# A change to a kernel

A Trainium2 kernel in raw Bass for eight cores. Each change is traced through the code before it is run; then its result is given, and at the end why.

## The inputs

From the reference program:

~~~python
kernel_name = 'mk_prb_d1_jaxref_1024_598236'
def setup_inputs(seed: int = 0):
    np.random.seed(seed)
    _w = jnp.asarray
    def _L0_attn_setup():
        import jax, jax.numpy as jnp
        import numpy as np
        D = 1024
        key = jax.random.key(seed)
        ks = jax.random.split(key, 7)
        s = D ** (-0.5)
        return {'x': jax.random.normal(ks[0], (8, 2048, D), dtype=jnp.float32), 'Wq': jax.random.normal(ks[1], (D, D), dtype=jnp.float32) * s, 'bq': jax.random.normal(ks[2], (D,), dtype=jnp.float32) * 0.01, 'Wk': jax.random.normal(ks[3], (D, D), dtype=jnp.float32) * s, 'bk': jax.random.normal(ks[4], (D,), dtype=jnp.float32) * 0.01, 'Wv': jax.random.normal(ks[5], (D, D), dtype=jnp.float32) * s, 'bv': jax.random.normal(ks[6], (D,), dtype=jnp.float32) * 0.01}
    _L0_attn_in = _L0_attn_setup()
    def _L0_ffn_setup():
        import jax, jax.numpy as jnp
        import numpy as np
        B, S, H, E = (2, 8192, 1024, 8)
        SCALE = 0.5
        key = jax.random.key(seed)
        k1, k2 = jax.random.split(key)
        x = jax.random.normal(k1, (B, S, H), dtype=jnp.float32)
        gate_w = jax.random.normal(k2, (E, H), dtype=jnp.float32) * 0.02
        coeff = SCALE * (1.0 + 0.05 * jnp.arange(E, dtype=jnp.float32))
        expert_w = coeff[:, None, None] * jnp.eye(H, dtype=jnp.float32)
        return {'x': x, 'gate_w': gate_w, 'expert_w': expert_w}
    _L0_ffn_in = _L0_ffn_setup()
    _d = {
        "L0_attn_x": _L0_attn_in["x"],
        "L0_attn_Wq": _L0_attn_in["Wq"],
        "L0_attn_bq": _L0_attn_in["bq"],
        "L0_attn_Wk": _L0_attn_in["Wk"],
        "L0_attn_bk": _L0_attn_in["bk"],
        "L0_attn_Wv": _L0_attn_in["Wv"],
        "L0_attn_bv": _L0_attn_in["bv"],
        "L0_ffn_gate_w": _L0_ffn_in["gate_w"],
        "L0_ffn_expert_w": _L0_ffn_in["expert_w"],
    }
    _x0 = _d["L0_attn_x"]
    _d["L0_attn_x"] = jax.random.normal(jax.random.fold_in(jax.random.key(seed), 1), (8, 4096, 1024), dtype=_x0.dtype)
    del _x0
    return _d
~~~

## The kernel

This version passes the check below. Parts that the changes do not touch are left out, as marked.

~~~python
import contextlib
import numpy as np
import ml_dtypes
import concourse.bass as bass
import concourse.mybir as mybir
from concourse.bass_utils import run_bass_kernel_spmd
F32 = mybir.dt.float32
BF16 = mybir.dt.bfloat16
U32 = mybir.dt.uint32
U8 = mybir.dt.uint8
Act = mybir.ActivationFunctionType
Alu = mybir.AluOpType
AX = mybir.AxisListType.X
S = 4096
D = 1024
E = 8
NT = S // 128
NB = S // 256
NP = 16 * NB
LEAD = 20
NX = 39
C0 = 144
G0 = -6
R0 = 134
CST = [1e-5, 0.0]
def half(n):
    return 2 * C0 + (11 * n) // 2
def units_before(c):
    return min(5 * NT, max(0, (c - G0) * 7 // 6))
T_AT = {half(n): n for n in range(NX)}
H0_AT = {half(n) + 2: n for n in range(NX)}
H1_AT = {half(n) + 4: n for n in range(NX)}
BASE_AT = {c + 1: u // 5 for c in range(G0, NP)
           for u in range(units_before(c), units_before(c + 1)) if u % 5 == 4}
LAST = max(NP, half(NX - 1) // 2 + 6)
def sub_step(b, k):
    return 16 * b + (-3, -2, -1)[k] if k < 3 else 16 * b + 2 * k - 5
SUB_AT = {sub_step(b, k): 8 * b + k for b in range(NB) for k in range(8)}
def build_nc():
    nc = bass.Bass("TRN2", target_bir_lowering=False, dynamic_dma_scratch_size=4096)
    def ext(name, shape, dt=F32):
        return nc.dram_tensor(name, shape, dt, kind="ExternalInput").ap()
    x_h = ext("x", [S, D])
    wq_h = ext("wq", [D, D])
    wk_h = ext("wk", [D, D])
    wv_h = ext("wvT", [D, D])
    ew_h = ext("ewp", [E * 256, 4096])
    gw_h = ext("gwb", [128, E * D])
    bqc_h = ext("bqc", [128, 8])
    bkc_h = ext("bkc", [128, 8])
    bvb_h = ext("bvb", [128, D])
    cst_h = ext("cst", [128, 8])
    idm_h = ext("idm", [128, 128])
    idmb_h = ext("idmb", [128, 128], BF16)
    rc_h = ext("rc", [128, 288])
    tri_h = ext("tri", [128, 256], BF16)
    zb_h = ext("zb", [128, D], BF16)
    zf_h = ext("zf", [128, D])
    out_h = nc.dram_tensor("out", [S + 128, D], F32, kind="ExternalOutput").ap()
    s_Q = nc.dram_tensor("s_Q", [NB, 128, 2048], BF16, kind="Internal").ap()
    s_xnb = nc.dram_tensor("s_xnb", [S + 128, D], BF16, kind="Internal").ap()
    s_W = nc.dram_tensor("s_W", [E * 256, 4096], BF16, kind="Internal").ap()
    base = 4224
    RB = base + 131072
    def at(name, shape, dt, off):
        return nc.alloc_sbuf_tensor_at(name, shape, dt, offset=off)
    V = at("V", [128, NT * D], BF16, base)
    xnT = at("xnT", [128, NT * D], BF16, base + 65536)
    ring = at("ring", [128, LEAD * 512], F32, RB)
    Qb = at("Qb", [128, 2 * 2048], BF16, RB + 40960)
    run = at("run", [128, 512], F32, RB + 49152)
    acc = at("acc", [128, 512], F32, RB + 51200)
    stag = at("stag", [128, 2 * D], F32, RB + 53248)
    ZB = RB + 61440
# ... lines 75 to 92 left out
    ohr = at("ohr", [128, 256], BF16, ZB + 2944)
    cpr = at("cpr", [128, 512], F32, ZB + 3456)
    Fr = at("Fr", [128, 256], F32, ZB + 5504)
    exr = at("exr", [128, 256], F32, ZB + 6528)
    r8 = at("r8", [128, 40], F32, ZB + 7552)
    cmr = at("cmr", [128, 256], F32, ZB + 7712)
    ofr = at("ofr", [128, 256], F32, ZB + 8736)
    posr = at("posr", [128, 32], F32, ZB + 9760)
    ttr = at("ttr", [128, 32], F32, ZB + 9888)
    rr = at("rr", [128, 32], F32, ZB + 10016)
    t39 = at("t39", [128, 4 * 39 + 4], F32, ZB + 10144)
    T1r = at("T1r", [128, 32 * 39], BF16, ZB + 10784)
    Bvr = at("Bvr", [128, 32 * 78], BF16, ZB + 13280)
    Ar = at("Ar", [128, 32 * 128], BF16, ZB + 18272)
    We = at("We", [128, 8 * D], BF16, ZB)
    xg = at("xg", [128, 2 * D], BF16, ZB + 16384)
    xgT = at("xgT", [128, D], BF16, ZB + 20480)
    ye = at("ye", [128, D], F32, ZB + 22528)
    SB = ZB + 28672
    ident = at("ident", [128, 128], F32, SB)
    identb = at("identb", [128, 128], BF16, SB + 512)
    logit = at("logit", [128, 256], F32, SB + 768)
    mv = at("mv", [128, 64], F32, SB + 1792)
    cq = at("cq", [128, 32], F32, SB + 1792)
# ... lines 117 to 119 left out
    rs1 = at("rs1", [128, 32], F32, SB + 2432)
    perm = at("perm", [128, 39], U32, SB + 2048)
    widx = at("widx", [128, 78], U32, SB + 2208)
    cst = at("cst_s", [128, 8], F32, SB + 2560)
    vb = at("vb", [128, 9], F32, SB + 2592)
    bqc = at("bqc_s", [128, 8], F32, SB + 2656)
    bkc = at("bkc_s", [128, 8], F32, SB + 2688)
# ... lines 127 to 129 left out
    linv = at("linv", [128, 2], F32, SB + 2816)
# ... lines 131 to 138 left out
    EPS, ZERO = cst[:, 0:1], cst[:, 1:2]
    nc.const_aps.register(F32, 0.0, ZERO)
    nc.const_aps.register(F32, 1e-5, EPS)
    def slot(j):
        o = 512 * (j % LEAD)
        return ring[:, o:o + 512]
    def ptile(c, t, q):
        o = 1024 * (c % LEAD) + 256 * t + 128 * q
        return ringP[:, o:o + 128]
    with contextlib.ExitStack() as es:
        def sem(name):
            return es.enter_context(nc.semaphore(name))
        pO = [es.enter_context(nc.psum_tensor(f"pO{q}", [128, D], F32)) for q in range(2)]
        pS = es.enter_context(nc.psum_tensor("pS", [128, D], F32))
        pM = es.enter_context(nc.psum_tensor("pM", [128, 512], F32))
        pE = es.enter_context(nc.psum_tensor("pE", [128, 512], F32))
        pMb = pM[:].bitcast(BF16)
        pEb = pE[:].bitcast(BF16)
        ld_c = sem("ld_c")
        ld_id = sem("ld_id")
        ld_bv = sem("ld_bv")
        ld_z = sem("ld_z")
        ld_x = [sem(f"ld_x{p}") for p in range(6)]
        ld_wv = [sem(f"ld_wv{p}") for p in range(8)]
        ld_wqk = sem("ld_wqk")
        v_pre = sem("v_pre")
        v_stat = sem("v_stat")
        a_rstd = sem("a_rstd")
        p_nmr = sem("p_nmr")
        a_xnb = sem("a_xnb")
        st_xnb = [sem(f"st_xnb{p}") for p in range(5)]
        t_tp = sem("t_tp")
# ... lines 171 to 180 left out
        a_Q = sem("a_Q")
# ... lines 182 to 201 left out
        a_P = sem("a_P")
        t_PV = sem("t_PV")
        p_add = sem("p_add")
        p_sum = sem("p_sum")
        p_fold = sem("p_fold")
        t_l = sem("t_l")
        v_l = sem("v_l")
        a_O = sem("a_O")
        v_O = sem("v_O")
        st_out = sem("st_out")
        cw = sem("cw")
        ld_rc = sem("ld_rc")
        v_oh = sem("v_oh")
        t_cnt = sem("t_cnt")
        v_inv = sem("v_inv")
        t_inv = sem("t_inv")
        v_perm = sem("v_perm")
        ld_w = [sem(f"ld_w{h}") for h in range(2)]
        ld_xg = [sem(f"ld_xg{p}") for p in range(2)]
        t_xT = sem("t_xT")
        a_xT = sem("a_xT")
        t_H = sem("t_H")
        a_y = sem("a_y")
        st_y = sem("st_y")
        blk = es.enter_context(nc.Block("main"))
        @blk.sync
        def _(sy):
            def load_x(i):
                p = i % 6
                sy.dma_start(xin[:, p * D:(p + 1) * D],
                             x_h[i * 128:(i + 1) * 128, :]).then_inc(ld_x[p], 16)
            for i in range(3):
                load_x(i)
            sy.dma_start(bvb[:], bvb_h).then_inc(ld_bv, 16)
            for i in range(3, 6):
                load_x(i)
            for i in range(NT):
                sy.wait_ge(a_xnb, i + 1)
                if i + 6 < NT:
                    load_x(i + 6)
                p = i % 5
                sy.dma_start(s_xnb[i * 128:(i + 1) * 128, :],
                             xnb[:, p * D:(p + 1) * D]).then_inc(st_xnb[p], 16)
            sy.wait_ge(v_V, NT)
            sy.wait_ge(t_uB, 1)
            for p in range(5):
                sy.wait_ge(st_xnb[p], 16 * ((NT + 4 - p) // 5))
            for k, e in ((3, 0), (1, 1), (2, 2)):
                sy.dma_start(G1[:, k * D:(k + 1) * D],
                             gw_h[:, e * D:(e + 1) * D]).then_inc(ld_g1, 16)
            for i in range(NT):
                p = i % 3
                if i >= 3:
                    sy.wait_ge(v_pd, i - 2)
                sy.dma_start(px1[:, p * D:(p + 1) * D],
                             x_h[i * 128:(i + 1) * 128, :]).then_inc(ld_px[p], 16)
            sy.dma_start(s_xnb[S:S + 128, :], zb_h).then_inc(ld_z, 16)
            sy.dma_start(out_h[S:S + 128, :], zf_h).then_inc(ld_z, 16)
            sy.wait_ge(v_pd, NT)
            sy.dma_start(px[:, D:2 * D], gw_h[:, 0:D]).then_inc(ld_g2, 16)
            for k in range(5):
                sy.dma_start(G2[:, k * D:(k + 1) * D],
                             gw_h[:, (k + 3) * D:(k + 4) * D]).then_inc(ld_g2, 16)
            def load_rx(i):
                p = i % 2
                if i >= 2:
                    sy.wait_ge(st_base[p], 16 * (i // 2))
                sy.dma_start(px[:, p * D:(p + 1) * D],
                             x_h[i * 128:(i + 1) * 128, :]).then_inc(ld_rx[p], 16)
            load_rx(0)
            sy.wait_ge(v_g2, 1)
            load_rx(1)
            for i in range(NT):
                p = i % 2
                sy.wait_ge(a_base, i + 1)
                sy.dma_start(out_h[i * 128:(i + 1) * 128, :],
                             px[:, p * D:(p + 1) * D]).then_inc(st_base[p], 16)
                if i + 2 < NT:
                    load_rx(i + 2)
            sy.wait_ge(v_rd, NT)
            sy.dma_start(rc[:], rc_h).then_inc(ld_rc, 16)
            sy.dma_start(tri[:], tri_h).then_inc(ld_rc, 16)
            sy.wait_ge(ld_z, 32)
        @blk.gpsimd
        def _(g):
            def load_wqk(n):
                wt, wh = (Wq, wq_h) if n < 8 else (Wk, wk_h)
                k = n % 8
                g.dma_start(wt[:, k * D:(k + 1) * D],
                            wh[k * 128:(k + 1) * 128, :]).then_inc(ld_wqk, 16)
            g.wait_ge(ld_x[0], 16)
            for k in range(8):
                g.dma_start(Wv[:, k * D:(k + 1) * D],
                            wv_h[k * 128:(k + 1) * 128, :]).then_inc(ld_wv[k], 16)
            for k in range(NT // 2):
                g.wait_ge(a_rstd, k + 1)
                g.tensor_tensor(nmr[:, 2 * k:2 * k + 2], nmean[:, 2 * k:2 * k + 2],
                                rstd[:, 2 * k:2 * k + 2], op=Alu.mult).then_inc(p_nmr, 1)
                if k == 1:
                    load_wqk(15)
                if k >= 1:
                    load_wqk(k - 1)
            g.tensor_scalar(rs1[:], rstd[:], 1.0, 1.0, op0=Alu.mult,
                            op1=Alu.add).then_inc(p_rs1, 1)
            def cast_w(n):
                r = slice(64 * n, 64 * n + 64)
                g.dma_start(s_W[r, :].rearrange("r (k f) -> (r k) f", f=D),
                            ew_h[r, :].rearrange("r (k f) -> (r k) f", f=D)
                            ).then_inc(cw, 16)
            adds = 0
            def psum(G):
# ... lines 313 to 316 left out
                if G % 8 == 0:
                    if G >= 8:
                        g.wait_ge(t_l, G // 8)
                    g.tensor_tensor(acc[:], P0, P1, op=Alu.add).then_inc(p_sum, 1)
                else:
                    g.wait_ge(p_sum, G)
                    g.tensor_tensor(acc[:], acc[:], P0, op=Alu.add).then_inc(p_add, 1)
                    adds += 1
                    g.wait_ge(p_add, adds)
                    g.tensor_tensor(acc[:], acc[:], P1, op=Alu.add).then_inc(p_sum, 1)
                if G % 8 == 7:
                    g.wait_ge(p_sum, G + 1)
                    g.tensor_tensor(acc[:, 0:256], acc[:, 0:256], acc[:, 256:512],
                                    op=Alu.add).then_inc(p_fold, 1)
            added = 0
            scattered = 0
            def add_out(b, q):
                g.wait_ge(st_y, 16 * scattered) if scattered else None
                src = stag[:, q * D:(q + 1) * D]
                i = 2 * b + q
                g.dma_start(out_h[i * 128:(i + 1) * 128, :], src,
                            accum_op=Alu.add).then_inc(st_out, 16)
            def gather_w(n, h):
                if n >= 1:
                    g.wait_ge(t_H, 2 * (n - 1) + h + 1)
                g.indirect_dma_start(
                    We[:, h * 4096:(h + 1) * 4096], None,
                    s_W, bass.IndirectOffsetOnAxis(widx[:, 2 * n + h:2 * n + h + 1], 0)
                ).then_inc(ld_w[h], 16)
            def gather_x(n):
                if n >= 2:
                    g.wait_ge(t_xT, n - 1)
                g.indirect_dma_start(
                    xg[:, (n % 2) * D:(n % 2 + 1) * D], None,
                    s_xnb, bass.IndirectOffsetOnAxis(perm[:, n:n + 1], 0)
                ).then_inc(ld_xg[n % 2], 16)
            for c in range(-LEAD, LAST + 1):
                G = (c + 3) // 2
                if c % 2 == 1 and 0 <= G < 8 * NB and G % 8 > 1:
                    psum(G)
                if c % 16 == 15 and 0 <= (c + 1) // 2 < 8 * NB:
                    psum((c + 1) // 2)
                if c % 16 == 0 and 0 <= c < NP:
                    psum(c // 2 + 1)
                n = (c - G0) // 4
                if (c - G0) % 4 == 0 and 0 <= n < 32:
                    cast_w(n)
                if c == R0 + 8:
# ... lines 365 to 367 left out
                    g.wait_ge(ld_z, 32)
                    gather_x(0)
                    g.wait_ge(v_perm, 2)
                    g.wait_ge(cw, 16 * 32)
                    gather_w(0, 0)
                    gather_w(0, 1)
                    gather_x(1)
                    for p in range(2):
                        g.wait_ge(st_base[p], 16 * 16)
                for h in (2 * c - 2, 2 * c - 1):
                    if h in T_AT and T_AT[h] + 2 < NX:
                        gather_x(T_AT[h] + 2)
                    if h in H0_AT and H0_AT[h] + 1 < NX:
                        gather_w(H0_AT[h] + 1, 0)
                    if h in H1_AT:
                        n = H1_AT[h]
                        if n + 1 < NX:
                            gather_w(n + 1, 1)
                        g.wait_ge(a_y, 2 * n + 2)
                        g.wait_ge(st_out, 16 * added)
                        g.indirect_dma_start(
                            out_h, bass.IndirectOffsetOnAxis(perm[:, n:n + 1], 0),
                            ye[:], None, compute_op=Alu.add).then_inc(st_y, 16)
                        scattered += 1
                if c % 16 == 0 and 16 <= c <= NP:
                    b = c // 16 - 1
                    for p in range(2):
                        g.wait_ge(st_base[p], 16 * (b + 1))
                    g.wait_ge(a_O, b + 1)
                    add_out(b, 0)
                    g.wait_ge(v_O, b + 1)
                    add_out(b, 1)
                    added += 2
            g.wait_ge(st_out, 32 * NB)
            g.wait_ge(st_y, 16 * NX)
        @blk.vector
        def _(v):
            v.memset(one_f[:], 1.0)
            v.memset(logit[:], 0.0)
            def stat(k):
                for a in range(2):
                    i = 2 * k + a
                    p = i % 6
                    v.wait_ge(ld_x[p], 16 * (i // 6 + 1))
                    if i >= 4:
                        v.drain()
                    for h in range(2):
                        o = (i % 4) * 12 + 6 * h
                        v.bn_stats(st6[:, o:o + 6],
                                   xin[:, p * D + h * 512:p * D + (h + 1) * 512])
                v.drain()
                for a in range(2):
                    i = 2 * k + a
                    o = (i % 4) * 12
                    v.bn_aggr(mv[:, 2 * i:2 * i + 2], st6[:, o:o + 12])
                v.drain()
                mvk = mv[:, 4 * k:4 * k + 4].rearrange("p (i m) -> p i m", m=2)
                v.tensor_scalar(nmean[:, 2 * k:2 * k + 2], mvk[:, :, 0], -1.0, None,
                                op0=Alu.mult).then_inc(v_stat, 1)
            for k in range(3):
                stat(k)
            v.wait_ge(ld_c, 64)
            v.tensor_copy(bqb[:], bqc[:])
            v.tensor_copy(bkB[:].rearrange("p (c m) -> p c m", c=8),
                          bkc[:].unsqueeze(2).to_broadcast([128, 8, 128])).then_inc(v_pre, 1)
            v.wait_ge(ld_bv, 16)
            pV = [pO[0], pO[1], pS]
            for i in range(NT):
                v.wait_ge(t_V, i + 1)
                v.tensor_tensor(V[:, i * D:(i + 1) * D], pV[i % 3][:], bvb[:],
                                op=Alu.add).then_inc(v_V, 1)
                if i % 2 == 0 and i + 7 < NT:
                    stat((i + 6) // 2)
            v.wait_ge(t_uB, 1)
# ... lines 442 to 447 left out
            def unit(xt, row, i, out):
                v.drain()
                v.scalar_tensor_tensor(dump[:], xt, nmean[:, i:i + 1], row,
                                       op0=Alu.add, op1=Alu.mult, accum_out=out)
# ... lines 452 to 467 left out
            def diff2():
                v.wait_ge(ld_g2, 96)
                for k in range(5):
                    op = v.tensor_tensor(G2[:, k * D:(k + 1) * D], G2[:, k * D:(k + 1) * D],
                                         px[:, D:2 * D], op=Alu.subtract)
                op.then_inc(v_g2, 1)
            def unit2(u):
                i, r = divmod(u, 5)
                p = i % 2
                if r == 0:
                    v.wait_ge(ld_rx[p], 16 * (i // 2 + 1))
                unit(px[:, p * D:(p + 1) * D], G2[:, r * D:(r + 1) * D], i,
                     logit[:, 8 * i + 3 + r:8 * i + 4 + r])
                if r == 4:
                    v.drain()
                    v.sem_inc(v_rd, 1)
            def runmax(j):
# ... lines 485 to 492 left out
                else:
                    v.drain()
                    v.tensor_tensor(run[:], run[:], ps, op=Alu.max).then_inc(v_max, 1)
                if k == 15:
                    v.drain()
                    v.tensor_tensor(run[:, 0:256], run[:, 0:256], run[:, 256:512],
                                    op=Alu.max).then_inc(v_fold, 1)
            def rowmax(b):
                v.wait_ge(t_mT, b + 1)
                v.tensor_reduce(mx[:], pM[:, 0:256].rearrange("p (q k) -> p q k", q=2),
                                axis=AX, op=Alu.max)
                v.drain()
                v.tensor_tensor(mx[:], mx[:], cq[:, 2 * b:2 * b + 2], op=Alu.add)
                v.drain()
                v.tensor_tensor(mx[:], mx[:], cq[:, 2 * b:2 * b + 2],
                                op=Alu.subtract).then_inc(v_mx, 1)
            def sub(G):
                if G % 8 == 0:
                    v.wait_ge(t_mB, G // 8 + 1)
                o = 512 * ((2 * G) % LEAD)
                s4 = ring[:, o:o + 1024].rearrange("p (t q) -> p t q", t=4)
                v.tensor_tensor(s4, s4, pM[:, 256:512].unsqueeze(1).to_broadcast([128, 4, 256]),
                                op=Alu.subtract).then_inc(v_sub, 1)
# ... lines 516 to 530 left out
            def mid(ap, n):
                return ap.unsqueeze(1).to_broadcast([128, n, ap.shape[1]])
            def last(ap, n):
                return ap.unsqueeze(2).to_broadcast([128, ap.shape[1], n])
            def route(k):
# ... lines 536 to 593 left out
                if k == 7:
# ... lines 595 to 609 left out
                    v.drain()
                    v.tensor_reduce(et, ge, axis=AX, op=Alu.add)
                    v.drain()
                    v.tensor_scalar(et, et, 7.0, 256.0, op0=Alu.min, op1=Alu.mult)
                    v.drain()
                    w3 = widx[:].rearrange("p (t h) -> p t h", h=2)
                    v.tensor_scalar(w3[:, :, 0], et, P2, None, op0=Alu.add)
                    v.tensor_scalar(w3[:, :, 1], et, P2, 1.0, op0=Alu.add, op1=Alu.add)
                    v.drain()
                    v.sem_inc(v_perm, 1)
            for c in range(-LEAD, LAST + 1):
                if c % 16 == 14 and 0 <= c < NP:
                    v.wait_ge(t_l, c // 16 + 1)
                    v.reciprocal(linv[:], pM[:, 0:2]).then_inc(v_l, 1)
                if c % 16 == 15 and 0 <= c < NP:
                    b = c // 16
                    v.wait_ge(t_PV, c + 1)
                    if b >= 1:
                        v.wait_ge(st_out, 32 * b)
                    v.drain()
                    v.tensor_scalar(stag[:, D:2 * D], pO[1][:], linv[:, 1:2], None,
                                    op0=Alu.mult).then_inc(v_O, 1)
                first = c in SUB_AT and SUB_AT[c] % 8 == 0
                if c in SUB_AT and not first:
                    sub(SUB_AT[c])
                if c + LEAD < NP:
                    runmax(c + LEAD)
                if c == G0 - 2:
                    diff2()
                for u in range(units_before(c), units_before(c + 1)):
                    unit2(u)
                if 0 <= c - R0 < 8:
                    route(c - R0)
                if (c + 4) % 16 == 0 and 0 <= (c + 4) // 16 < NB:
                    rowmax((c + 4) // 16)
                if first:
                    sub(SUB_AT[c])
        @blk.scalar
        def _(a):
            a.dma_start(identb[:], idmb_h).then_inc(ld_c, 16)
            a.dma_start(cst[:], cst_h).then_inc(ld_c, 16)
            a.dma_start(bqc[:], bqc_h).then_inc(ld_c, 16)
            a.dma_start(bkc[:], bkc_h).then_inc(ld_c, 16)
            a.dma_start(ident[:], idm_h).then_inc(ld_id, 16)
            a.wait_ge(ld_c, 64)
            def small(k):
                a.wait_ge(v_stat, k + 1)
                mvk = mv[:, 4 * k:4 * k + 4].rearrange("p (i m) -> p i m", m=2)
                if k:
                    a.drain()
                a.activation(lnv[:], mvk[:, :, 1], Act.Ln, bias=EPS, scale=1.0)
                a.drain()
                a.activation(rstd[:, 2 * k:2 * k + 2], lnv[:], Act.Exp, bias=ZERO,
                             scale=-0.5).then_inc(a_rstd, 1)
            def norm(i):
                if i % 2 == 0:
                    a.wait_ge(p_nmr, i // 2 + 1)
                if i >= 5:
                    a.wait_ge(t_tp, i - 4)
                    a.wait_ge(st_xnb[i % 5], 16 * (i // 5))
                a.activation(xnb[:, (i % 5) * D:(i % 5 + 1) * D],
                             xin[:, (i % 6) * D:(i % 6 + 1) * D], Act.Identity,
                             bias=nmr[:, i:i + 1], scale=rstd[:, i:i + 1]
                             ).then_inc(a_xnb, 1)
# ... lines 674 to 679 left out
            for i in range(NT):
                a.wait_ge(t_tp, i + 1)
                a.copy(xnT[:, i * D:(i + 1) * D], tpb[i % 2][:]).then_inc(a_xnT, 1)
                if i % 2 == 0 and 2 + i // 2 < NT // 2:
                    small(2 + i // 2)
# ... lines 685 to 687 left out
            for c in range(8):
                a.wait_ge(t_M, c + 1)
                a.copy(Mt[:, c * D:(c + 1) * D], pX[c % 3][:]).then_inc(a_M, 1)
            bank = [pO[0][:, 0:512], pO[0][:, 512:D], pO[1][:, 0:512], pO[1][:, 512:D],
                    pS[:, 0:512], pS[:, 512:D]]
            a.wait_ge(v_vb, 1)
            for k in range(64):
# ... lines 695 to 703 left out
                a.activation(dst, bank[k % 6].rearrange("p (a q) -> p a q", a=2),
                             Act.Identity, bias=vb[:, j:j + 1], scale=1.0).then_inc(a_Q, 1)
                if j == 7 and gq >= 1:
                    a.wait_ge(a_Q, k + 1)
                    for h in range(2):
                        a.dma_start(s_Q[2 * gq + h],
# ... lines 710 to 713 left out
            def evict_x(n):
                a.wait_ge(t_xT, n + 1)
                if n >= 1:
                    a.wait_ge(t_H, 2 * n)
                a.copy(xgT[:], pEb[:]).then_inc(a_xT, 1)
            def evict_y(n, h):
                a.wait_ge(t_H, 2 * n + h + 1)
                if n >= 1 and h == 0:
                    a.wait_ge(st_y, 16 * n)
                a.copy(ye[:, h * 512:(h + 1) * 512], pE[:]).then_inc(a_y, 1)
            def evict_job(h):
                if h in T_AT:
                    evict_x(T_AT[h])
                if h in H0_AT:
                    evict_y(H0_AT[h], 0)
                if h in H1_AT:
                    evict_y(H1_AT[h], 1)
            for c in range(-LEAD, LAST + 1):
                if c % 16 == 15 and 0 <= c < NP:
                    b = c // 16
                    a.wait_ge(v_l, b + 1)
                    a.wait_ge(t_PV, c + 1)
                    if b >= 1:
                        a.wait_ge(st_out, 32 * b)
                    a.activation(stag[:, 0:D], pO[0][:], Act.Copy, bias=0.0,
                                 scale=linv[:, 0:1]).then_inc(a_O, 1)
                evict_job(2 * c)
                j = c + LEAD
                if j < NP:
                    a.wait_ge(t_S, j + 1)
                    if c >= 0:
                        a.wait_ge(p_sum, c // 2 + 1)
                    if j == 8:
                        a.wait_ge(st_Q[1], 32 * 4)
                        a.wait_ge(st_Q[0], 32 * 3)
                    a.copy(slot(j), pS[:, (j % 2) * 512:(j % 2 + 1) * 512]).then_inc(a_S, 1)
                    if j % 16 == 15 and j // 16 + 2 < NB:
                        b = j // 16 + 2
                        a.dma_start(Qb[:, (b % 2) * 2048:(b % 2 + 1) * 2048],
                                    s_Q[b]).then_inc(ld_Qb[b % 2], 16)
                if c - 1 in SUB_AT:
                    G = SUB_AT[c - 1]
                    a.wait_ge(v_sub, G + 1)
                    o = 512 * ((2 * G) % LEAD)
                    src = ring[:, o:o + 1024].rearrange("p (a s) -> p a s", a=2)
                    dst = ringP[:, 2 * o:2 * o + 2048].rearrange(
                        "p (a s) -> p a s", a=2)[:, :, 0:512]
                    a.activation(dst, src, Act.Exp, bias=ZERO,
                                 scale=1.0 / 32.0).then_inc(a_P, 1)
                evict_job(2 * c + 1)
                if c in BASE_AT:
                    i = BASE_AT[c]
                    a.wait_ge(v_rd, i + 1)
                    xp = px[:, (i % 2) * D:(i % 2 + 1) * D]
                    a.activation(xp, xp, Act.Identity, bias=nmr[:, i:i + 1],
                                 scale=rs1[:, i:i + 1]).then_inc(a_base, 1)
        @blk.tensor
        def _(t):
            t.wait_ge(ld_c, 64)
            tpb = [pMb, pEb]
            def turn(i):
                t.wait_ge(a_xnb, i + 1)
                if i >= 2:
                    t.wait_ge(a_xnT, i - 1)
                for dc in range(8):
                    tr = t.transpose(tpb[i % 2][:, dc * 128:(dc + 1) * 128],
                                     xnb[:, (i % 5) * D + dc * 128:
                                         (i % 5) * D + (dc + 1) * 128], identb[:])
                tr.then_inc(t_tp, 1)
            pX = [pO[0], pO[1], pS]
            def vmm(i, dc):
                for h in range(2):
                    mm = t.matmul(pX[i % 3][:, h * 512:(h + 1) * 512], xnT4[:, i, dc, :],
                                  Wv[:, dc * D + h * 512:dc * D + (h + 1) * 512],
                                  start=(dc == 0), stop=(dc == 7))
                return mm
# ... lines 790 to 792 left out
            for dc in range(8):
                t.wait_ge(ld_wv[dc], 16)
                for i in range(3):
                    mm = vmm(i, dc)
# ... lines 797 to 841 left out
            for k in range(64):
                gq, j = divmod(k, 8)
                if k >= 6:
                    t.wait_ge(a_Q, k - 5)
                for dc in range(8):
                    mm = t.matmul(bank[k % 6], Mt[:, dc * D + j * 128:dc * D + (j + 1) * 128],
# ... lines 848 to 850 left out
            def scores(j):
                b, k = divmod(j, 16)
                if j == 0:
                    t.wait_ge(a_Q, 60)
                if j >= 2:
                    t.wait_ge(v_max, j - 1)
                if k == 0 and b >= 2:
                    t.wait_ge(ld_Qb[b % 2], 16 * (b // 2))
                for kt in range(2):
                    o = (j % 2) * 512 + kt * 256
                    for dc in range(8):
                        mm = t.matmul(pS[:, o:o + 256], xnT4[:, 2 * k + kt, dc, :],
                                      Qb4[:, b % 2, dc, :], start=(dc == 0), stop=(dc == 7))
                mm.then_inc(t_S, 1)
            def pv(c):
                b, k = divmod(c, 16)
                if k % 2 == 0:
                    t.wait_ge(a_P, c // 2 + 1)
                if k == 0:
                    t.wait_ge(a_O, b) if b else t.wait_ge(a_Q, 64)
                    t.wait_ge(v_O, b) if b else None
                for kt in range(2):
                    for q in range(2):
                        for h in range(2):
                            mm = t.matmul(pO[q][:, h * 512:(h + 1) * 512], ptile(c, kt, q),
                                          V3[:, 2 * k + kt, h * 512:(h + 1) * 512],
                                          start=(k + kt == 0), stop=(k == 15 and kt == 1))
                mm.then_inc(t_PV, 1)
            def turn_xg(n):
                t.wait_ge(ld_xg[n % 2], 16 * (n // 2 + 1))
                t.wait_ge(a_y, 2 * n) if n else t.wait_ge(v_perm, 1)
                for dc in range(8):
                    tr = t.transpose(pEb[:, dc * 128:(dc + 1) * 128],
                                     xg[:, (n % 2) * D + dc * 128:
                                        (n % 2) * D + (dc + 1) * 128], identb[:])
                tr.then_inc(t_xT, 1)
            def expert(n, h):
                t.wait_ge(ld_w[h], 16 * (n + 1))
                t.wait_ge(a_xT, n + 1) if h == 0 else t.wait_ge(a_y, 2 * n + 1)
                for dc in range(8):
                    mm = t.matmul(pE[:], xgT[:, dc * 128:(dc + 1) * 128],
                                  We[:, h * 4096 + dc * 512:h * 4096 + (dc + 1) * 512],
                                  start=(dc == 0), stop=(dc == 7))
                mm.then_inc(t_H, 1)
            def job(h):
                if h in T_AT:
                    turn_xg(T_AT[h])
                if h in H0_AT:
                    expert(H0_AT[h], 0)
                if h in H1_AT:
                    expert(H1_AT[h], 1)
            for c in range(-LEAD, LAST + 1):
                if 0 <= c < NP:
                    pv(c)
                job(2 * c)
                if c + LEAD < NP:
                    scores(c + LEAD)
                b = (c + 4) // 16
                if (c + 4) % 16 == 0 and 0 <= b < NB:
                    t.wait_ge(v_fold, b + 1)
                    if b == 0:
                        t.wait_ge(ld_id, 16)
                        t.wait_ge(v_vb, 1)
                    else:
                        t.wait_ge(v_sub, 8 * b)
                    if b >= 2:
                        t.wait_ge(v_l, b - 1)
                    for q in range(2):
                        tr = t.transpose(pM[:, q * 128:(q + 1) * 128],
                                         run[:, q * 128:(q + 1) * 128], ident[:])
                    tr.then_inc(t_mT, 1)
                b = (c + 3) // 16
                if (c + 3) % 16 == 0 and 0 <= b < NB:
                    t.wait_ge(v_mx, b + 1)
                if (c + 3) % 16 == 0 and b >= 1:
                    t.wait_ge(p_fold, b)
                    for q in range(2):
# ... lines 928 to 949 left out
def _host_inputs(inputs):
    f32 = np.float32
    bf = ml_dtypes.bfloat16
    def arr(n):
        return np.asarray(inputs[n], f32)
# ... lines 955 to 966 left out
    tri = np.zeros((128, 256), f32)
    tri[:, 0:128] = p[:, None] < p[None, :]
    tri[:, 128:256] = 1.0
    ewp = ew.reshape(E, 2, 512, 8, 128).transpose(0, 4, 1, 3, 2).reshape(E * 256, 4096)
    return {
        "wq": np.ascontiguousarray(arr("L0_attn_Wq")),
        "wk": np.ascontiguousarray(arr("L0_attn_Wk")),
        "wvT": np.ascontiguousarray(arr("L0_attn_Wv").T),
        "ewp": np.ascontiguousarray(ewp),
        "gwb": np.ascontiguousarray(np.broadcast_to(
            arr("L0_ffn_gate_w").reshape(1, E * D), (128, E * D))),
        "bqc": np.ascontiguousarray(arr("L0_attn_bq").reshape(8, 128).T),
        "bkc": np.ascontiguousarray(arr("L0_attn_bk").reshape(8, 128).T),
        "bvb": np.ascontiguousarray(np.broadcast_to(arr("L0_attn_bv"), (128, D))),
        "cst": np.ascontiguousarray(np.broadcast_to(
            np.array(CST + [0.0] * 6, f32), (128, 8))),
        "idm": np.eye(128, dtype=f32),
        "idmb": np.eye(128, dtype=bf),
        "rc": rc,
        "tri": tri.astype(bf),
        "zb": np.zeros((128, D), bf),
        "zf": np.zeros((128, D), f32),
    }
_NC_CACHE = {}
# ... lines 991 to 1003 left out
    if S not in _NC_CACHE:
# ... lines 1005 to 1009 left out
~~~

## The check

Each version is built for the chip and then run in the instruction-level simulator with its race detector on. The run must end, and the outputs must be finite and agree with the reference within bounds. A version can fail by a data race, a semaphore race, a deadlock, NaN or inf, wrong values, a read of memory that it has not written, or a refusal by the build. The simulator fills memory that was never written with NaN and refuses most reads of bytes that still belong to an earlier tile.

## Change 1, to the kernel above

~~~diff
--- before.py
+++ after.py
@@ -19,14 +19,13 @@
 NP = 16 * NB
 LEAD = 20
 NX = 39
-C0 = 144
+C0 = 127
 G0 = -6
-R0 = 134
-CST = [1e-5, 0.0]
+R0 = 117
 def half(n):
-    return 2 * C0 + (11 * n) // 2
+    return 2 * C0 + 6 * n
 def units_before(c):
-    return min(5 * NT, max(0, (c - G0) * 7 // 6))
+    return min(5 * NT, max(0, (c - G0) * 4 // 3))
 T_AT = {half(n): n for n in range(NX)}
 H0_AT = {half(n) + 2: n for n in range(NX)}
 H1_AT = {half(n) + 4: n for n in range(NX)}
@@ -49,7 +48,6 @@
     bqc_h = ext("bqc", [128, 8])
     bkc_h = ext("bkc", [128, 8])
     bvb_h = ext("bvb", [128, D])
-    cst_h = ext("cst", [128, 8])
     idm_h = ext("idm", [128, 128])
     idmb_h = ext("idmb", [128, 128], BF16)
     rc_h = ext("rc", [128, 288])
@@ -105,9 +103,9 @@
     Bvr = at("Bvr", [128, 32 * 78], BF16, ZB + 13280)
     Ar = at("Ar", [128, 32 * 128], BF16, ZB + 18272)
     We = at("We", [128, 8 * D], BF16, ZB)
-    xg = at("xg", [128, 2 * D], BF16, ZB + 16384)
-    xgT = at("xgT", [128, D], BF16, ZB + 20480)
-    ye = at("ye", [128, D], F32, ZB + 22528)
+    xg = at("xg", [128, D], BF16, ZB + 16384)
+    xgT = at("xgT", [128, D], BF16, ZB + 18432)
+    ye = at("ye", [128, 2 * D], F32, ZB + 20480)
     SB = ZB + 28672
     ident = at("ident", [128, 128], F32, SB)
     identb = at("identb", [128, 128], BF16, SB + 512)
@@ -161,6 +159,7 @@
         ld_x = [sem(f"ld_x{p}") for p in range(6)]
         ld_wv = [sem(f"ld_wv{p}") for p in range(8)]
         ld_wqk = sem("ld_wqk")
+        v_cst = sem("v_cst")
         v_pre = sem("v_pre")
         v_stat = sem("v_stat")
         a_rstd = sem("a_rstd")
@@ -207,7 +206,6 @@
         t_l = sem("t_l")
         v_l = sem("v_l")
         a_O = sem("a_O")
-        v_O = sem("v_O")
         st_out = sem("st_out")
         cw = sem("cw")
         ld_rc = sem("ld_rc")
@@ -217,12 +215,12 @@
         t_inv = sem("t_inv")
         v_perm = sem("v_perm")
         ld_w = [sem(f"ld_w{h}") for h in range(2)]
-        ld_xg = [sem(f"ld_xg{p}") for p in range(2)]
+        ld_xg = sem("ld_xg")
         t_xT = sem("t_xT")
         a_xT = sem("a_xT")
         t_H = sem("t_H")
         a_y = sem("a_y")
-        st_y = sem("st_y")
+        st_y = [sem(f"st_y{p}") for p in range(2)]
         blk = es.enter_context(nc.Block("main"))
         @blk.sync
         def _(sy):
@@ -230,11 +228,18 @@
                 p = i % 6
                 sy.dma_start(xin[:, p * D:(p + 1) * D],
                              x_h[i * 128:(i + 1) * 128, :]).then_inc(ld_x[p], 16)
-            for i in range(3):
-                load_x(i)
+            load_x(0)
+            sy.dma_start(identb[:], idmb_h).then_inc(ld_id, 16)
+            load_x(1)
+            load_x(2)
+            sy.wait_ge(ld_wv[4], 16)
+            load_x(3)
             sy.dma_start(bvb[:], bvb_h).then_inc(ld_bv, 16)
-            for i in range(3, 6):
-                load_x(i)
+            load_x(4)
+            load_x(5)
+            sy.dma_start(bqc[:], bqc_h).then_inc(ld_c, 16)
+            sy.dma_start(bkc[:], bkc_h).then_inc(ld_c, 16)
+            sy.dma_start(ident[:], idm_h).then_inc(ld_c, 16)
             for i in range(NT):
                 sy.wait_ge(a_xnb, i + 1)
                 if i + 6 < NT:
@@ -330,11 +335,15 @@
                                     op=Alu.add).then_inc(p_fold, 1)
             added = 0
             scattered = 0
+            def all_scattered():
+                if scattered >= 1:
+                    g.wait_ge(st_y[0], 16 * ((scattered + 1) // 2))
+                if scattered >= 2:
+                    g.wait_ge(st_y[1], 16 * (scattered // 2))
             def add_out(b, q):
-                g.wait_ge(st_y, 16 * scattered) if scattered else None
-                src = stag[:, q * D:(q + 1) * D]
                 i = 2 * b + q
-                g.dma_start(out_h[i * 128:(i + 1) * 128, :], src,
+                g.wait_ge(a_O, i + 1)
+                g.dma_start(out_h[i * 128:(i + 1) * 128, :], stag[:, q * D:(q + 1) * D],
                             accum_op=Alu.add).then_inc(st_out, 16)
             def gather_w(n, h):
                 if n >= 1:
@@ -344,12 +353,18 @@
                     s_W, bass.IndirectOffsetOnAxis(widx[:, 2 * n + h:2 * n + h + 1], 0)
                 ).then_inc(ld_w[h], 16)
             def gather_x(n):
-                if n >= 2:
-                    g.wait_ge(t_xT, n - 1)
+                if n >= 1:
+                    g.wait_ge(t_xT, n)
                 g.indirect_dma_start(
-                    xg[:, (n % 2) * D:(n % 2 + 1) * D], None,
-                    s_xnb, bass.IndirectOffsetOnAxis(perm[:, n:n + 1], 0)
-                ).then_inc(ld_xg[n % 2], 16)
+                    xg[:], None, s_xnb, bass.IndirectOffsetOnAxis(perm[:, n:n + 1], 0)
+                ).then_inc(ld_xg, 16)
+            def scatter_y(n):
+                g.wait_ge(a_y, 2 * n + 2)
+                g.wait_ge(st_out, 16 * added)
+                g.indirect_dma_start(
+                    out_h, bass.IndirectOffsetOnAxis(perm[:, n:n + 1], 0),
+                    ye[:, (n % 2) * D:(n % 2 + 1) * D], None,
+                    compute_op=Alu.add).then_inc(st_y[n % 2], 16)
             for c in range(-LEAD, LAST + 1):
                 G = (c + 3) // 2
                 if c % 2 == 1 and 0 <= G < 8 * NB and G % 8 > 1:
@@ -371,37 +386,34 @@
                     g.wait_ge(cw, 16 * 32)
                     gather_w(0, 0)
                     gather_w(0, 1)
-                    gather_x(1)
                     for p in range(2):
                         g.wait_ge(st_base[p], 16 * 16)
-                for h in (2 * c - 2, 2 * c - 1):
-                    if h in T_AT and T_AT[h] + 2 < NX:
-                        gather_x(T_AT[h] + 2)
+                for h in (2 * c - 1, 2 * c):
+                    if h in T_AT and T_AT[h] + 1 < NX:
+                        gather_x(T_AT[h] + 1)
                     if h in H0_AT and H0_AT[h] + 1 < NX:
                         gather_w(H0_AT[h] + 1, 0)
+                    if h in H1_AT and H1_AT[h] + 1 < NX:
+                        gather_w(H1_AT[h] + 1, 1)
+                for h in (2 * c - 2, 2 * c - 1):
                     if h in H1_AT:
-                        n = H1_AT[h]
-                        if n + 1 < NX:
-                            gather_w(n + 1, 1)
-                        g.wait_ge(a_y, 2 * n + 2)
-                        g.wait_ge(st_out, 16 * added)
-                        g.indirect_dma_start(
-                            out_h, bass.IndirectOffsetOnAxis(perm[:, n:n + 1], 0),
-                            ye[:], None, compute_op=Alu.add).then_inc(st_y, 16)
+                        scatter_y(H1_AT[h])
                         scattered += 1
                 if c % 16 == 0 and 16 <= c <= NP:
                     b = c // 16 - 1
                     for p in range(2):
                         g.wait_ge(st_base[p], 16 * (b + 1))
-                    g.wait_ge(a_O, b + 1)
+                    all_scattered()
                     add_out(b, 0)
-                    g.wait_ge(v_O, b + 1)
                     add_out(b, 1)
                     added += 2
             g.wait_ge(st_out, 32 * NB)
-            g.wait_ge(st_y, 16 * NX)
+            g.wait_ge(st_y[0], 16 * 20)
+            g.wait_ge(st_y[1], 16 * 19)
         @blk.vector
         def _(v):
+            v.memset(cst[:, 0:1], 1e-5)
+            v.memset(cst[:, 1:2], 0.0).then_inc(v_cst, 1)
             v.memset(one_f[:], 1.0)
             v.memset(logit[:], 0.0)
             def stat(k):
@@ -426,7 +438,7 @@
                                 op0=Alu.mult).then_inc(v_stat, 1)
             for k in range(3):
                 stat(k)
-            v.wait_ge(ld_c, 64)
+            v.wait_ge(ld_c, 48)
             v.tensor_copy(bqb[:], bqc[:])
             v.tensor_copy(bkB[:].rearrange("p (c m) -> p c m", c=8),
                           bkc[:].unsqueeze(2).to_broadcast([128, 8, 128])).then_inc(v_pre, 1)
@@ -621,14 +633,6 @@
                 if c % 16 == 14 and 0 <= c < NP:
                     v.wait_ge(t_l, c // 16 + 1)
                     v.reciprocal(linv[:], pM[:, 0:2]).then_inc(v_l, 1)
-                if c % 16 == 15 and 0 <= c < NP:
-                    b = c // 16
-                    v.wait_ge(t_PV, c + 1)
-                    if b >= 1:
-                        v.wait_ge(st_out, 32 * b)
-                    v.drain()
-                    v.tensor_scalar(stag[:, D:2 * D], pO[1][:], linv[:, 1:2], None,
-                                    op0=Alu.mult).then_inc(v_O, 1)
                 first = c in SUB_AT and SUB_AT[c] % 8 == 0
                 if c in SUB_AT and not first:
                     sub(SUB_AT[c])
@@ -646,12 +650,7 @@
                     sub(SUB_AT[c])
         @blk.scalar
         def _(a):
-            a.dma_start(identb[:], idmb_h).then_inc(ld_c, 16)
-            a.dma_start(cst[:], cst_h).then_inc(ld_c, 16)
-            a.dma_start(bqc[:], bqc_h).then_inc(ld_c, 16)
-            a.dma_start(bkc[:], bkc_h).then_inc(ld_c, 16)
-            a.dma_start(ident[:], idm_h).then_inc(ld_id, 16)
-            a.wait_ge(ld_c, 64)
+            a.wait_ge(v_cst, 1)
             def small(k):
                 a.wait_ge(v_stat, k + 1)
                 mvk = mv[:, 4 * k:4 * k + 4].rearrange("p (i m) -> p i m", m=2)
@@ -718,9 +717,10 @@
                 a.copy(xgT[:], pEb[:]).then_inc(a_xT, 1)
             def evict_y(n, h):
                 a.wait_ge(t_H, 2 * n + h + 1)
-                if n >= 1 and h == 0:
-                    a.wait_ge(st_y, 16 * n)
-                a.copy(ye[:, h * 512:(h + 1) * 512], pE[:]).then_inc(a_y, 1)
+                if n >= 2 and h == 0:
+                    a.wait_ge(st_y[n % 2], 16 * (n // 2))
+                o = (n % 2) * D + h * 512
+                a.copy(ye[:, o:o + 512], pE[:]).then_inc(a_y, 1)
             def evict_job(h):
                 if h in T_AT:
                     evict_x(T_AT[h])
@@ -735,8 +735,9 @@
                     a.wait_ge(t_PV, c + 1)
                     if b >= 1:
                         a.wait_ge(st_out, 32 * b)
-                    a.activation(stag[:, 0:D], pO[0][:], Act.Copy, bias=0.0,
-                                 scale=linv[:, 0:1]).then_inc(a_O, 1)
+                    for q in range(2):
+                        a.activation(stag[:, q * D:(q + 1) * D], pO[q][:], Act.Copy,
+                                     bias=0.0, scale=linv[:, q:q + 1]).then_inc(a_O, 1)
                 evict_job(2 * c)
                 j = c + LEAD
                 if j < NP:
@@ -769,7 +770,7 @@
                                  scale=rs1[:, i:i + 1]).then_inc(a_base, 1)
         @blk.tensor
         def _(t):
-            t.wait_ge(ld_c, 64)
+            t.wait_ge(ld_id, 16)
             tpb = [pMb, pEb]
             def turn(i):
                 t.wait_ge(a_xnb, i + 1)
@@ -867,22 +868,22 @@
                 if k % 2 == 0:
                     t.wait_ge(a_P, c // 2 + 1)
                 if k == 0:
-                    t.wait_ge(a_O, b) if b else t.wait_ge(a_Q, 64)
-                    t.wait_ge(v_O, b) if b else None
+                    t.wait_ge(a_O, 2 * b - 1) if b else t.wait_ge(a_Q, 64)
                 for kt in range(2):
                     for q in range(2):
+                        if k + kt == 0 and q == 1 and b:
+                            t.wait_ge(a_O, 2 * b)
                         for h in range(2):
                             mm = t.matmul(pO[q][:, h * 512:(h + 1) * 512], ptile(c, kt, q),
                                           V3[:, 2 * k + kt, h * 512:(h + 1) * 512],
                                           start=(k + kt == 0), stop=(k == 15 and kt == 1))
                 mm.then_inc(t_PV, 1)
             def turn_xg(n):
-                t.wait_ge(ld_xg[n % 2], 16 * (n // 2 + 1))
+                t.wait_ge(ld_xg, 16 * (n + 1))
                 t.wait_ge(a_y, 2 * n) if n else t.wait_ge(v_perm, 1)
                 for dc in range(8):
                     tr = t.transpose(pEb[:, dc * 128:(dc + 1) * 128],
-                                     xg[:, (n % 2) * D + dc * 128:
-                                        (n % 2) * D + (dc + 1) * 128], identb[:])
+                                     xg[:, dc * 128:(dc + 1) * 128], identb[:])
                 tr.then_inc(t_xT, 1)
             def expert(n, h):
                 t.wait_ge(ld_w[h], 16 * (n + 1))
@@ -909,7 +910,6 @@
                 if (c + 4) % 16 == 0 and 0 <= b < NB:
                     t.wait_ge(v_fold, b + 1)
                     if b == 0:
-                        t.wait_ge(ld_id, 16)
                         t.wait_ge(v_vb, 1)
                     else:
                         t.wait_ge(v_sub, 8 * b)
@@ -978,8 +978,6 @@
         "bqc": np.ascontiguousarray(arr("L0_attn_bq").reshape(8, 128).T),
         "bkc": np.ascontiguousarray(arr("L0_attn_bk").reshape(8, 128).T),
         "bvb": np.ascontiguousarray(np.broadcast_to(arr("L0_attn_bv"), (128, D))),
-        "cst": np.ascontiguousarray(np.broadcast_to(
-            np.array(CST + [0.0] * 6, f32), (128, 8))),
         "idm": np.eye(128, dtype=f32),
         "idmb": np.eye(128, dtype=bf),
         "rc": rc,
~~~

### Trace

1. The diff, hunk by hunk.
 - Constants: `C0`=127, `R0`=117, `half(n)` = 254+6n, unit rate 4/3; `CST` removed.
 - `cst_h` removed here and in the host; `cst` filled by two VectorE memsets, new `v_cst`.
 - `xg` shrinks to one slot at ZB+16384; `xgT` moves to ZB+18432; `ye` becomes two slots at ZB+20480.
 - `v_O` removed; `ld_xg` becomes one semaphore; `st_y` becomes two.
 - SyncE issues `identb` (`ld_id`), `bqc`, `bkc`, `ident` (`ld_c`, 48) and waits `ld_wv[4]`.
 - GpSimd: `all_scattered`, `add_out` waits `a_O`, new `gather_x`, `scatter_y`, shifted triggers.
 - VectorE loses its output eviction; ScalarE evicts both `pO` halves; `evict_y` alternates slots.
 - TensorE: `pv`, `turn_xg` and the first wait change; the later `ld_id` wait goes.

2. Layout. `xg` occupies 16384..18432, `xgT` 18432..20480, `ye` 8192 bytes from 20480 to 28672, exactly where `SB` begins. `Ar` spans 18272..26464 and `Bvr` ends at 18272, so all three reuse routing bytes. `xg` for n=0 covers the same bytes as before, behind the same (partly left out) wait. `ye` is written after `t_H`, which follows `ld_w`, which follows `v_perm` 2, so routing is finished. The placement of `px` and `G2` is left out. If `px` fills 20480..28672, the old `ye` at 22528..26624 already touched both of its slots, so nothing new is shown there.

3. Constants. `v.memset(cst[:, 1:2], 0.0).then_inc(v_cst, 1)` follows the 1e-5 memset on VectorE, a strict FIFO by the Trainium skill's TensorE page. ScalarE's first instruction is `a.wait_ge(v_cst, 1)`, before any `EPS` or `ZERO` read. Columns 2 to 7 have no printed reader.

4. Identity loads. TensorE waits `ld_id` 16 for `identb`. `ident` is first read at c=-4, b=0; the remaining wait there is `v_vb`, presumably set by VectorE (its line is left out) after `v.wait_ge(ld_c, 48)`, the full count of three loads, so `ident` has landed. ScalarE no longer waits for `bqc`, but its printed code reads only `vb`. `sy.wait_ge(ld_wv[4], 16)` needs GpSimd's loads, which need only `ld_x[0]`, already issued. No cycle.

5. Schedule. `units_before(114)` = 120·4//3 = 160, so the last base step is 114 and routing starts at 117. Routing ends at 124, gathers start at 125, the first job is at 127. The last `cast_w` is n=31 at c=118, before the wait for `cw` 512 at 125. Keys 254+6n, +2 and +4 are even and distinct. n=38 has T at c=241, H1 at 243, scatter at 244; `LAST`=256. TensorE's routing lines are left out; route(7) at 124 now shares its step with rowmax, and TensorE waits `v_mx` at 125, so a `t_inv` producer after that wait would cycle. The printed lines do not show its step.

6. Does GpSimd hang now that it waits in the same step as TensorE? `gather_x(n+1)` at c=127+3n waits `t_xT` n+1, from TensorE's `job(2*c)` in that step. That job needs `pv(c)`, whose `a_P` comes from ScalarE at step c-2 or earlier, and `a_y` 2n from ScalarE at c-1. ScalarE's `p_sum` c//2+1 comes from GpSimd step c-1 or earlier. `gather_w(n+1,0)` waits `t_H` 2n+1 from step 128+3n, and `gather_w(n+1,1)` waits `t_H` 2n+2 from 129+3n. No edge points to a later GpSimd step.

7. `xg` with one slot: `gather_x(1)` waits `t_xT` 1, so turn 0 has read it; `turn_xg(1)` waits `ld_xg` 32. For n=38 the values are 38 and 624. Only one gather is in flight, so the single semaphore is sound.

8. Output eviction. ScalarE waits `v_l` and `t_PV`, then raises `a_O` twice. For b=1 TensorE waits `a_O` 1 before `pO[0]` and 2 before `pO[1]`; for b=15, 29 and 30. Each `pO` holds 1024 fp32, two banks, so writing `pO[0]` beside a read of `pO[1]` touches different banks. `linv` is rewritten only after the next block's `t_l`, which follows TensorE's wait for both evictions. `stag` reuse waits `st_out` 32·b. `add_out` waits 2b+1 and 2b+2. This closes.

9. `ye` reuse: `evict_y(2,0)` waits `st_y[0]` 16, scatter 0; `evict_y(38,0)` waits `st_y[0]` 304, the nineteen even scatters 0..36. `all_scattered` with 3 waits 32 and 16; the end waits 320 and 304, for 20 and 19. The `ye` bytes and counts are safe.

10. Are consecutive scatters into `out_h` still ordered? Formerly `evict_y(n,0)` waited `st_y` 16·n, so scatter n-1 had landed before `ye` n was written, and scatter n waited `a_y`. Now `scatter_y(n)` waits `a_y` 2n+2 and `st_out`; `a_y` leads back only to `st_y` of scatter n-2. Scatter 0 issues at c=130 and scatter 1 at 133, and no wait for `st_y[0]` sits between. `all_scattered` runs only at multiples of 16, such as 144. Scatters 37 (c=241) and 38 (c=244) likewise have nothing between them.

11. Do the destinations overlap? Both use `out_h` whole with `compute_op=Alu.add`, indices from `perm`. There are 39·128 = 4992 slots for 4096 tokens, so about 896 are padding, and `out_h` has 128 extra rows at S that suit padding. The index computation in `route` is left out, but neighbouring all-padding tiles would add to the same extra rows; token rows are presumably disjoint. The Trainium skill's DMA page says two DMAs through one engine or queue are not ordered, and that an accumulating DMA must wait for an earlier DMA's semaphore on the same bytes. Being issued from one engine does not order them.

12. Weighing. Hang, layout, gather and eviction questions close on printed lines, apart from the unseen `t_inv` step and the left-out placement of `px` and `G2`. The open fault is adjacent accumulating scatters into `out_h`, whose completion wait disappeared when `ye` was doubled. Values would probably survive, since padding rows likely add zeros into rows beyond S. A detector that goes by ordering would report a data race on DRAM. A pass remains possible if it takes one queue as ordered or sees only disjoint rows. The forecast is a data race.

Verdict before the run: it fails with a data race (chance of passing: 36 in 100).

### Result

The version failed with a data race.

~~~text
RaceCondition: Single-core race (core 0)
READ(out) without proper synchronization with prior op WRITE(out) that updates st_y0 to 288, but this READ only waited on st_y0 >= 272. Both are SDMA packets (numbered per (queue, engine) ring, over the whole run, in the order their producers registered them): prior is packet #227 on SWDGE queue 0 (qPoolDynamic) engine 0; current is packet #231 on SWDGE queue 0 (qPoolDynamic) engine 0: same ring (engine 0), but no packet from #227 up to (not including) #231 carries DMB, and a bit on the later packet itself orders nothing before it. Remedy: DMB on the earlier packet (or one between them) if the [cut]
Prior Instruction I-1673 :  PL DMACopy out=[dt.float32@out_set:[[1024, 4224], [1, 1024]]] in=[dt.float32@ye_85_set:[[2048, 128], [1, 1024]], dt.uint32@perm_95_set+34:[[39, 128], [1, 1]], R[Pool_last_index]] queue=qPoolDynamic mode=Copy oob_is_err=True cce_op=AluOpType.add single_packet=False ant_dge_precooked=False  update:S[st_y0]+=16
Current Instruction I-1698 :  PL DMACopy out=[dt.float32@out_set:[[1024, 4224], [1, 1024]]] in=[dt.float32@ye_85_set+1024:[[2048, 128], [1, 1024]], dt.uint32@perm_95_set+35:[[39, 128], [1, 1]], R[Pool_last_index]] queue=qPoolDynamic mode=Copy oob_is_err=True cce_op=AluOpType.add single_packet=False ant_dge_precooked=False  update:S[st_y1]+=16
~~~

## Why change 1 failed

Another version passed the same check. Against the failing version:

~~~diff
--- before.py
+++ after.py
@@ -361,6 +361,7 @@
             def scatter_y(n):
                 g.wait_ge(a_y, 2 * n + 2)
                 g.wait_ge(st_out, 16 * added)
+                all_scattered()
                 g.indirect_dma_start(
                     out_h, bass.IndirectOffsetOnAxis(perm[:, n:n + 1], 0),
                     ye[:, (n % 2) * D:(n % 2 + 1) * D], None,
~~~

The message names `I-1673` (`perm_95_set+34`, scatter 34) and `I-1698` (`+35`, scatter 35). Both run `compute_op=Alu.add` into `out_h`.

Scatter 34 is the eighteenth even one and brings `st_y0` to 288. Before scatter 35, `evict_y(34, 0)` waits `st_y[0]` at 16·17 = 272, which is scatter 32. `g.wait_ge(a_y, 2 * n + 2)` carries no later count of `st_y[0]` than that, and no `all_scattered` falls between the issues at c=232 and c=235.

The old code also issued each scatter with no direct `g.wait_ge` on `st_y`; it was safe because `evict_y` waited `st_y` at `16 * n` to reuse the single `ye`. Doubling `ye` removed it.

The deciding rule: a shared ring does not order a DMA that reads bytes after an earlier DMA that writes them, as the message shows for these two, and by the Trainium skill's DMA page an accumulate must wait for the earlier DMA's semaphore on the same bytes.

The repair's `all_scattered()` runs with `scattered` at 35, so it waits 288 and 272. That is real ordering.

On a chip a lost addition is possible by that page. The overlap is likely in padding rows, which gather `zb` zeros and would add zero; the index lines are left out, so harm to the numbers is unclear and not run.

The trace in hindsight. Step 10 decided it, with step 11 supplying the rule. One slip: step 10 says `a_y` "leads back only to `st_y` of scatter n-2"; it also reaches n-3, and for scatter 35 the reported 272 is scatter 32, waited for in `evict_y(34, 0)`. Scatter n-1 stays uncovered, so the finding stands. Step 11's padding overlap and disjoint token rows rest on left-out `route` lines; the late pair 34 and 35 fits that guess without proving it. The passing version shares the schedule, layout and eviction, so step 5's `t_inv` doubt does not end in a hang under the simulator, and step 2's `px` doubt raises no complaint there.

To carry over. When a staging buffer for accumulating scatters is doubled, check whether the old buffer-reuse wait was also the only thing ordering successive scatters into the same destination; a shared queue does not replace it.
